# A change to a kernel

A Trainium2 kernel in raw Bass. Each change is traced through the code before it is run; then its result is given, and at the end why.

## The inputs

From the reference program:

~~~python
kernel_name = 'mk_perceiver_d2_seqx_r8_9fe096'
~~~

The reference program's inputs, by name, type and shape:

~~~text
x: float32 [32, 64, 512]
ctx_4096: float32 [32, 128, 512]
L0_xattn_Wq: float32 [1536, 512]
L0_xattn_Wk: float32 [384, 512]
L0_xattn_Wv: float32 [384, 512]
L0_xattn_Wo: float32 [512, 1536]
L0_attn_Wq: float32 [512, 512]
L0_attn_bq: float32 [512]
L0_attn_Wk: float32 [512, 512]
L0_attn_bk: float32 [512]
L0_attn_Wv: float32 [512, 512]
L0_attn_bv: float32 [512]
L0_attn_Wo: float32 [512, 512]
L0_attn_bo: float32 [512]
L0_ffn_gate_w: float32 [512, 8]
L0_ffn_up_w: float32 [512, 1024]
L0_ffn_down_w: float32 [1024, 512]
L0_ffn_fc1_w: float32 [512, 256]
L0_ffn_fc2_w: float32 [256, 512]
L0_ffn_expert_w: float32 [256, 256]
L0_ffn_ln_gamma: float32 [512]
L0_ffn_ln_beta: float32 [512]
L1_xattn_Wq: float32 [512, 4096]
L1_xattn_Wk: float32 [512, 512]
L1_xattn_Wv: float32 [512, 512]
L1_xattn_Wo: float32 [4096, 512]
L1_attn_Wq: float32 [512, 512]
L1_attn_Wk: float32 [512, 128]
L1_attn_Wv: float32 [512, 128]
L1_attn_Wo: float32 [512, 512]
L1_ffn_W: float32 [512, 512]
L1_ffn_b: float32 [512]
~~~

## The kernel

This version passes the check below. Parts that the changes do not touch are left out, as marked.

~~~python
from contextlib import ExitStack
import numpy as np
import concourse.bass as bass
from concourse import mybir
F32 = mybir.dt.float32
BF16 = mybir.dt.bfloat16
ALU = mybir.AluOpType
ACT = mybir.ActivationFunctionType
AX = mybir.AxisListType
P = 128
B, L, D = 32, 64, 512
S = 128
KC = D // P
NT = B * L // P
GB = 4
GT = GB * L // P
NG = B // GB
KV = 4
KEYS = S + L
EPS = 1e-5
HI, LO = 0, 1
# ... lines 22 to 29 left out
        self.scale = float(hd) ** -0.5
        self.fills = [("q", n) for n in range(self.nh // 2)] + [("kc", 0), ("kl", 0), ("vc", 0), ("vl", 0)]
        self.nf = len(self.fills)
# ... lines 33 to 37 left out
class Self:
    def __init__(self, name, rope):
        self.name, self.rope = name, rope
# ... lines 41 to 47 left out
        self.nf = len(self.fills)
        self.nrope = 3 if rope else 0
class Ffn:
    hidden, lat, experts = 1024, 256, 8
    fills = [("f", 0), ("u", 0), ("u", 1), ("u", 2), ("u", 3), ("e", 0), ("g", 0), ("g", 1)]
    nf = len(fills)
    chunks = [("up", 0, 2), ("up", 2, 2), ("fc1", 0, KC), ("gate", 0, KC), ("expert", 0, 2),
              ("fc2", 0, 2), ("down", 0, 4), ("down", 4, 4)]
A0 = Self("L0_attn", False)
A1 = Self("L1_attn", True)
F0 = Ffn()
# ... lines 59 to 64 stand in the diff
def build(nc, a, out, layers=6):
    ctx = ExitStack()
    with ctx:
        def sb(name, shape, dt):
            return ctx.enter_context(nc.sbuf_tensor(name, shape, dt))
        def sem(name):
            return ctx.enter_context(nc.semaphore(name))
        bank = [ctx.enter_context(nc.psum_tensor(f"bank{i}", [P, 512], F32)) for i in range(8)]
        proj_ps, score_ps, turn_ps, pv_ps, out_ps = bank[0:2], bank[2:4], bank[4:6], bank[6], bank[7]
        scratch = nc.dram_tensor("xn_scratch", (NT, P, 2, KC, P), BF16).ap()
        X = sb("X", [P, NT, D], F32)
        identf = sb("identf", [P, P], F32)
        neghalf = sb("neghalf", [P, PREP_T], F32)
        credit = sb("credit", [P, 8], F32)
        carrier = sb("carrier", [P, 8], F32)
        scales = sb("scales", [P, 4], F32)
        stats = sb("stats", [P, PREP_T, 6], F32)
        meanvar = sb("meanvar", [P, PREP_T, 2], F32)
        vareps = sb("vareps", [P, PREP_T], F32)
        rstd = sb("rstd", [P, PREP_T], F32)
        xn = sb("xn", [P, PREP_T, D], F32)
        xt = sb("xt", [P, 2, 2, KC, P], BF16)
        wstage = sb("wstage", [P, 2, 2048], F32)
        xg = sb("xg", [P, 2, GT, 2, KC, P], BF16)
        consts = sb("consts", [P, 8 + 64 + 128 + 64 + 64], F32)
        hmask, cmask, perm = consts[:, 0:8], consts[:, 8:72], consts[:, 72:200]
# ... lines 91 to 96 stand in the diff
        class Carve:
            def __init__(self):
                self.at = 0
            def __call__(self, shape, dt):
                n = int(np.prod(shape)) * (2 if dt == F32 else 1)
                ap = arena[:, self.at:self.at + n]
                self.at += n
                assert self.at <= ARENA, self.at
# ... lines 105 to 111 left out
        cv = Carve()
# ... lines 113 to 118 left out
        q = cv([2, 2, GB * 8 * L], BF16)
# ... lines 120 to 122 left out
        nbias = cv([4], F32)
        rowsum = cv([4], F32)
        rinv = cv([4], F32)
        probs = cv([4, KEYS], F32)
        pT1 = cv([2, 512], BF16)
        pT2 = cv([2, 2, 512], BF16)
# ... lines 129 to 147 stand in the diff
              "fc2": cv([2, 2, D], BF16), "down": cv([2, Ffn.hidden // P, D], BF16)}
        hT = cv([2, 2, 8, GT * P], BF16)
        fT = cv([2, 2, GT * P], BF16)
        eT = cv([2, 2, 2, GT * P], BF16)
        relu32, sq32 = cv([512], F32), cv([512], F32)
        logits, top8 = cv([2, 8], F32), cv([2, 8], F32)
# ... lines 154 to 157 left out
        cv = Carve()
# ... lines 159 to 166 left out
        q32 = cv([PREP_T, D], F32)
        xq = cv([PREP_T, D], BF16)
        xqT = cv([2, KC, P], BF16)
        yb, gl = cv([2, D], F32), cv([2, D], F32)
        names = ("x_in ident_set ident_ok const_ok x_out credits scratch_in "
                 "ln_stat ln_mv ln_var ln_rstd ln_xn "
# ... lines 173 to 179 stand in the diff
        sm = {n: sem(n) for n in names}
        w_in = [sem("w_in0"), sem("w_in1")]
        xg_in = [sem("xg_in0"), sem("xg_in1")]
        xt_out = [sem("xt_out0"), sem("xt_out1")]
        START = 1
        once = "x_in ident_set ident_ok const_ok x_out bias_in wt_in gb_in ctx_in wsum wsum_ps wm wt_ok".split()
# ... lines 186 to 188 left out
        def block_of(kind, c, **raised):
            plan.append((kind, dict(done), c))
            for n, k in raised.items():
                done[n] += k
        for n in range(layers):
            if n < 5:
                block_of("prep", None, ln_stat=NT // PREP_T, ln_mv=NT // PREP_T, ln_var=NT // PREP_T,
                         ln_rstd=NT // PREP_T, ln_xn=NT, proj_full=NT, proj_hi=NT, proj_free=NT)
            if n in (0, 3):
                c = X0 if n == 0 else X1
                f, j, t = KV * NG * c.nf, KV * B, KV * NT
                block_of("cross", c, proj_full=f, proj_hi=f, proj_free=f, s_full=j * c.sbanks, nmax=j,
                         nbias_ok=j, exp_ok=j, rinv_ok=j, p_ok=j, t_full=j, t_hi=j, t_free=j,
                         pv_full=j, pv_hi=j, pv_free=j, o_full=t, o_free=t, w_hi=KV * len(c.chunks),
                         w_free=KV * len(c.chunks), ctx_ok=KV * NG, xg=KV * NG, zero_ok=2)
# ... lines 204 to 211 stand in the diff
            if n == 2:
                c = F0
                f = NG * c.nf
                block_of("ffn0", c, proj_full=f, proj_hi=f, proj_free=f, h_hi=NG * 4, h_ok=NG * 4, gate_ok=NT,
                         o_full=NT, pv_full=NT, pv_free=NT, sh_ok=NT, y_stat=NT, y_mv=NT, y_var=NT,
                         y_rstd=NT, y_n=NT, y_g=NT, y_b=NT, x_ok=NT, w_hi=len(c.chunks), w_free=len(c.chunks), xg=NG)
            if n == 5:
                block_of("ffn1", None)
        def wchunk(c, part, name, i, n):
            hd = c.hd
            if name == "wq":
                w = wq[:, part, 0:KC * c.nh * hd].rearrange("p (k m) -> p k m", k=KC)
# ... lines 224 to 252 left out
        def slots(c, last):
            f = iter(range(c.nf)) if not last else iter(())
            per = [2, 2, 2, 2] if c.nf == 8 else [2, 2, 1, 1]
            order = []
            def fill():
# ... lines 258 to 278 left out
        def cross_loop(eng, c, head, step):
            with eng.Fori(0, KV) as kvh:
# ... lines 281 to 290 left out
                for par in (0, 1):
                    for what, n in slots(c, par == 1):
                        if what == "fill":
                            step(what, n, kvh * NG + (NG - 2 + par + 1), 1 - par)
                        else:
                            step(what, n, kvh * NG + (NG - 2 + par), par)
        def swdst(c, part, name, i, n):
            m = D if name in ("wq", "wo", "bv", "bo") else c.kvc * P
            return sw[name][:, part, i:i + n, 0:m], P, m
# ... lines 300 to 320 stand in the diff
            return order + [("fill", n, 1) for n in range(4, 8) if not last] + [("down", 1, 0)]
        def walk(eng, first, order, c, step):
            for what, n in first:
                step(what, n, 0, 0)
            with eng.Fori(0, NG // 2 - 1) as i:
                for par in (0, 1):
                    for what, n, ahead in order(c, False):
                        step(what, n, i * 2 + (par + ahead), (par + ahead) % 2)
            for par in (0, 1):
# ... lines 330 to 340 stand in the diff
        def xtile(t):
            return X[:, bass.ds(t, 1), :].rearrange("p o d -> p (o d)")
        def carry(eng, col):
            if eng is nc.gpsimd:
                eng.tensor_tensor(carrier[:, col:col + 1], neghalf[:, 0:1], neghalf[:, 0:1], ALU.mult)
            else:
                eng.memset(carrier[:, col:col + 1], 0.0)
        block = ctx.enter_context(nc.Block())
        @block.sync
        def _(sp):
# ... lines 351 to 355 left out
            sp.dma_start(X[:, :, :], a["x"].rearrange("(t p) d -> p t d", p=P)).then_inc(sm["x_in"], 16)
            sp.dma_start(consts[:, :], a["consts"]).then_inc(sm["bias_in"], 16)
            sp.dma_start(bqk[:, :, :], a["L0_attn_bqk"]).then_inc(sm["bias_in"], 16)
            def prep(t0):
                with sp.Fori(0, NT // PREP_T) as i:
                    for t in range(PREP_T):
                        slot = t % 2
                        sp.wait_ge(sm["proj_free"], 2 + t0["proj_full"] + i * PREP_T + (t + 1))
                        sp.dma_start(scratch[bass.ds(i * PREP_T + t, 1), :, :, :, :].rearrange("o p s k t -> p (o s k t)"),
                                     xt[:, slot].rearrange("p s k t -> p (s k t)")).then_inc(xt_out[slot], 16)
                for slot in (0, 1):
                    sp.wait_ge(xt_out[slot], 16 + 16 * (t0["ln_var"] - START + NT // PREP_T) * PREP_T // 2)
            def cross(t0, c):
# ... lines 369 to 376 left out
                def group_in(U, par, gi):
                    sp.wait_ge(sm["proj_full"], t0["proj_full"] - c.nf + U * c.nf)
# ... lines 379 to 387 left out
                with sp.Fori(0, KV) as h:
                    for n, (name, i, k) in enumerate(c.chunks):
                        slot = n % 2
                        _, rows, m = wchunk(c, HI, name, i, k)
# ... lines 392 to 396 left out
            def simple(t0, c, src, dst):
                for n, (name, i, k) in enumerate(c.chunks):
                    _, rows, m = dst(c, HI, name, i, k)
                    sp.wait_ge(sm["w_free"], t0["w_hi"] + (n + 1))
                    sp.dma_start(stage_of(n % 2, rows, k, m), src(name, i, k)).then_inc(w_in[n % 2], 16)
                with sp.Fori(0, NG // 2) as i:
                    for par in (0, 1):
                        sp.wait_ge(sm["proj_full"], t0["proj_full"] - c.nf + (i * 2 + par) * c.nf)
# ... lines 405 to 416 left out
            def ffn0(t0, c):
                sp.wait_ge(sm["o_full"], t0["o_full"])
                for n, t in (("gamma", gamma), ("beta", beta)):
                    sp.dma_start(t, a["L0_ffn_ln_" + n].rearrange("(o m) -> o m", o=1).to_broadcast([P, D])).then_inc(sm["gb_in"], 16)
                simple(t0, c, lambda n, i, k: a["L0_ffn_" + n + "_w"].rearrange("(k p) m -> p k m", p=P)[:, i:i + k, :], fwdst)
            def ffn1(t0):
# ... lines 423 to 426 left out
                sp.dma_start(brow, a["L1_ffn_b"].rearrange("(o m) -> o m", o=1).to_broadcast([P, D])).then_inc(sm["wt_in"], 16)
# ... lines 428 to 432 left out
                sp.wait_ge(sm["x_out"], 16 * NT)
# ... lines 434 to 440 left out
            if layers < 6:
                sp.wait_ge(sm["o_free"], 1 + done["o_free"])
                sp.wait_ge(sm["x_ok"], done["x_ok"])
                sp.dma_start(out.rearrange("(t p) d -> p t d", p=P), X[:, :, :]).then_inc(sm["x_out"], 16)
                sp.wait_ge(sm["x_out"], 16)
        @block.gpsimd
        def _(pool):
            pool.memset(neghalf[:, :], -0.5).then_inc(sm["ident_set"], 1)
            pool.memset(identf[:, :], 0.0).then_inc(sm["ident_set"], 1)
            pool.wait_ge(sm["ident_set"], 2)
            pool.affine_select(out=identf[:, :], in_=identf[:, :], compare_op=ALU.not_equal, fill=1.0,
                               base=0, pattern=[[-1, P]], channel_multiplier=1).then_inc(sm["ident_ok"], 1)
            pool.memset(row0[:, :], 0.0).then_inc(sm["ident_set"], 1)
            pool.wait_ge(sm["ident_set"], 3)
# ... lines 455 to 460 stand in the diff
                    pool.tensor_tensor(rstd[:, :], vareps[:, :], neghalf[:, :], ALU.pow).then_inc(sm["ln_rstd"], 1)
            def cross(t0, c):
                def ctx_split(U, par):
                    pool.wait_ge(sm["ctx_in"], 16 * (t0["ctx_ok"] - START) + U * 16 + 16)
                    pool.wait_ge(sm["proj_full"], t0["proj_full"] - c.nf + U * c.nf)
# ... lines 466 to 468 left out
                    pool.tensor_tensor(cT[:, par, LO], cstage[:, :, :], cT[:, par, HI], ALU.subtract).then_inc(sm["ctx_ok"], 1)
                def step(what, n, U, par):
                    J = t0["exp_ok"] + U * GB + n
                    pool.wait_ge(sm["nmax"], J + 1)
                    pool.tensor_tensor(nbias[:, 0:c.pairs], negmax[:, 0:c.pairs], scales[:, 0:c.pairs], ALU.mult).then_inc(sm["nbias_ok"], 1)
                    pool.wait_ge(sm["rinv_ok"], J + 1)
                    pool.tensor_tensor(probs[:, 0:c.pairs, :], probs[:, 0:c.pairs, :],
                                       rinv[:, 0:c.pairs].unsqueeze(2).to_broadcast([P, c.pairs, KEYS]), ALU.mult).then_inc(sm["p_ok"], 1)
                pool.wait_ge(sm["o_full"], t0["o_full"])
                pool.wait_ge(sm["x_ok"], t0["x_ok"])
                pool.memset(pT2.bitcast(F32), 0.0).then_inc(sm["zero_ok"], 1)
                pool.memset(scales[:, :], c.scale).then_inc(sm["zero_ok"], 1)
                pool.wait_ge(sm["zero_ok"], t0["zero_ok"] + 2)
                with pool.Fori(0, KV) as kvh:
# ... lines 483 to 488 left out
                    for par in (0, 1):
                        if par == 0:
                            ctx_split(kvh * NG + (NG - 1), 1)
                        for n in range(GB):
                            step("scores", n, kvh * NG + (NG - 2 + par), par)
            def self_(t0, c):
                pool.wait_ge(sm["o_full"], t0["o_full"])
                pool.memset(vx.bitcast(F32), 0.0).then_inc(sm["zero_ok"], 1)
                pool.wait_ge(sm["bias_in"], 32)
                def step(what, n, U, par):
                    if what == "fill" and c.fills[n][0] == "r":
                        m = c.fills[n][1]
                        N = t0["rope_ok"] + U * c.nrope + m
                        w = GT * P * (1 if m == 2 else 2)
                        pool.wait_ge(sm["rot_ok"], N + 1)
                        pool.tensor_tensor(rt1[:, 0:w], rt1[:, 0:w], rt2[:, 0:w], ALU.add).then_inc(sm["rope_ok"], 1)
# ... lines 505 to 516 stand in the diff
            def ffn0(t0, c):
                pool.wait_ge(sm["gb_in"], 32)
                def step(what, n, U, par):
                    if what == "fill" and c.fills[n][0] == "u":
                        m = c.fills[n][1]
                        pool.wait_ge(sm["h_hi"], t0["h_hi"] + U * 4 + (m + 1))
                        pool.tensor_tensor(hT[:, par, LO, 2 * m:2 * m + 2, :], sq32.rearrange("p (c t) -> p c t", c=2),
                                           hT[:, par, HI, 2 * m:2 * m + 2, :], ALU.subtract).then_inc(sm["h_ok"], 1)
                    if what == "down":
# ... lines 526 to 529 left out
                        pool.tensor_tensor(yn, yn, gamma, ALU.mult).then_inc(sm["y_g"], 1)
                        pool.wait_ge(sm["y_g"], N + 1)
                        pool.tensor_tensor(yn, yn, beta, ALU.add).then_inc(sm["y_b"], 1)
                        pool.wait_ge(sm["y_b"], N + 1)
                        pool.tensor_tensor(xtile(U * GT + n), xtile(U * GT + n), yn, ALU.add).then_inc(sm["x_ok"], 1)
                walk(pool, ffn_first(c), ffn_order, c, step)
            def ffn1(t0):
                pool.wait_ge(sm["o_full"], t0["o_full"])
                pool.memset(ones, 1.0).then_inc(sm["zero_ok"], 1)
                with pool.Fori(0, NT // PREP_T) as i:
# ... lines 540 to 543 left out
                    for t in range(PREP_T):
                        pool.tensor_tensor(xtile(i * PREP_T + t), xtile(i * PREP_T + t), xn[:, t, :], ALU.add).then_inc(sm["xz_ok"], 1)
# ... lines 546 to 553 left out
        def _(act):
            def prep(t0):
                with act.Fori(0, NT // PREP_T) as i:
                    for t in range(PREP_T):
                        f = i * PREP_T + t
                        slot = t % 2
                        act.wait_ge(sm["proj_full"], t0["proj_full"] + f + 1)
# ... lines 561 to 564 left out
                        act.activation(xt[:, slot, HI], bank[t % 2][:, :].rearrange("p (k t) -> p k t", k=KC), ACT.Copy).then_inc(sm["proj_hi"], 1)
            def cross(t0, c):
                def head(h):
                    act.wait_ge(sm["o_full"], t0["o_full"] + h * NT)
                    for n, (name, i, k) in enumerate(c.chunks):
                        slot = n % 2
                        dst, rows, m = wchunk(c, HI, name, i, k)
                        half = len(c.chunks) // 2
                        act.wait_ge(w_in[slot], 8 * (t0["w_hi"] - START) + h * (16 * half) + 16 * (n // 2 + 1))
                        act.activation(dst, stage_of(slot, rows, k, m), ACT.Copy).then_inc(sm["w_hi"], 1)
                def step(what, n, U, par):
                    J = U * GB + n + t0["exp_ok"]
                    if what == "fill":
                        src, dst = fill_io(c, c.fills[n], par, HI)(proj_ps[n % 2])
                        act.wait_ge(sm["proj_full"], t0["proj_full"] + U * c.nf + (n + 1))
                        act.activation(dst, src, ACT.Copy).then_inc(sm["proj_hi"], 1)
                    elif what == "scores":
                        act.wait_ge(sm["nbias_ok"], J + 1)
                        for j in range(c.pairs):
                            e = act.activation(probs[:, j, :], score_ps[j // 2][:, (j % 2) * KEYS:(j % 2 + 1) * KEYS],
                                               ACT.Exp, bias=nbias[:, j:j + 1], scale=c.scale,
                                               accum_out=rowsum[:, j:j + 1])
                        e.then_inc(sm["exp_ok"], 1)
                    elif what == "turn":
                        w = c.pairs * P
                        lo = 64 * (n % 2)
                        act.wait_ge(sm["t_full"], J + 1)
                        act.activation(pT1[:, HI, 0:w], turn_ps[0][:, 0:w], ACT.Copy)
                        act.activation(pT2[lo:lo + 64, n % 2, HI, 0:w], turn_ps[1][lo:lo + 64, 0:w], ACT.Copy).then_inc(sm["t_hi"], 1)
                    elif what == "pv":
                        act.wait_ge(sm["pv_full"], t0["pv_full"] + U * GB + (n + 1))
                        dst = att[0:c.hd, HI, 0:c.nh * P].rearrange("p (h t) -> p h t", h=c.nh)[:, :, 64 * (n % 2):64 * (n % 2) + 64]
                        act.activation(dst, pv_ps[0:c.hd, 0:c.nh * L].rearrange("p (h t) -> p h t", h=c.nh), ACT.Copy).then_inc(sm["pv_hi"], 1)
                act.wait_ge(sm["zero_ok"], t0["zero_ok"] + 2)
                cross_loop(act, c, head, step)
            def weights(t0, c, dst):
                act.wait_ge(sm["o_full"], t0["o_full"])
                act.wait_ge(sm["x_ok"], t0["x_ok"])
                for n, (name, i, k) in enumerate(c.chunks):
                    d, rows, m = dst(c, HI, name, i, k)
                    act.wait_ge(w_in[n % 2], 8 * (t0["w_hi"] - START) + 16 * (n // 2 + 1))
                    act.activation(d, stage_of(n % 2, rows, k, m), ACT.Copy).then_inc(sm["w_hi"], 1)
            def self_(t0, c):
                weights(t0, c, swdst)
                act.wait_ge(sm["zero_ok"], t0["zero_ok"] + 1)
                act.wait_ge(sm["bias_in"], 32)
                def step(what, n, U, par):
                    if what == "fill":
# ... lines 613 to 615 left out
                        if kind in "qk" and not c.rope:
                            act.wait_ge(sm["proj_full"], F)
# ... lines 618 to 621 left out
                            e.then_inc(sm["proj_hi"], 1)
                        elif kind in "qk":
                            w = GT * P * (2 if kind == "q" else 1)
                            act.wait_ge(sm["proj_full"], F)
                            act.activation(raw32[:, 0:w], ps[:, 0:w], ACT.Copy).then_inc(sm["proj_hi"], 1)
                        elif kind == "r":
                            w = GT * P * (1 if m == 2 else 2)
                            act.wait_ge(sm["rope_ok"], t0["rope_ok"] + U * c.nrope + (m + 1))
                            act.activation(rope_dst(m, par, HI), rt1[:, 0:w].rearrange("p (c t) -> p c t", t=GT * P),
                                           ACT.Copy).then_inc(sm["proj_hi"], 1)
                        else:
                            act.wait_ge(sm["proj_full"], F)
                            act.activation(sv[:, HI, m, 0:c.kvc * P], ps[:, 0:c.kvc * P], ACT.Copy).then_inc(sm["proj_hi"], 1)
                    elif what == "expand":
                        act.wait_ge(sm["proj_free"], 2 + t0["proj_full"] + U * c.nf + c.nf)
                        if n == 1:
                            act.wait_ge(sm["pv_full"], t0["pv_full"] + U * GT)
                        elif not (isinstance(U, int) and U == 0):
                            act.wait_ge(sm["pv_full"], t0["pv_full"] + U * GT - 1)
                        for b in range(2):
                            for j in range(2):
                                for part in (HI, LO):
                                    at = vx_at + ((n * 2 + part) * 2 + b) * KC * 4 * P + 64 * j
                                    dst = bass.AP(tensor=arena[:, :].tensor, offset=arena[64 * j:64 * j + 64, at:at + 1].offset,
                                                  ap=[[ARENA, 64], [4 * P, c.kvc], [P + HD, 4], [1, HD]])
                                    src = sv[64 * b:64 * b + 64, part, n, 0:c.kvc * P].rearrange("p (c j t d) -> p c j t d", j=2, t=4, d=HD)[:, :, j]
# ... lines 648 to 655 stand in the diff
                    elif what == "pve":
                        act.wait_ge(sm["pv_full"], t0["pv_full"] + U * GT + (n + 1))
                        act.activation(satt[:, HI], pv_ps[:, :].rearrange("p (c t) -> p c t", c=KC), ACT.Copy).then_inc(sm["pv_hi"], 1)
                walk(act, self_first(c), self_order, c, step)
            def ffn0(t0, c):
                weights(t0, c, fwdst)
                def step(what, n, U, par):
                    if what == "fill":
                        kind, m = c.fills[n]
                        ps = proj_ps[n % 2]
                        F = t0["proj_full"] + U * c.nf + (n + 1)
                        act.wait_ge(sm["proj_full"], F)
                        two = ps[:, :].rearrange("p (c t) -> p c t", c=2)
                        if kind == "u":
                            act.activation(relu32, ps[:, :], ACT.Relu).then_inc(sm["proj_hi"], 1)
                            act.wait_ge(sm["proj_free"], 2 + F)
                            act.activation(hT[:, par, HI, 2 * m:2 * m + 2, :], sq32.rearrange("p (c t) -> p c t", c=2),
                                           ACT.Copy).then_inc(sm["h_hi"], 1)
                        elif kind == "f":
                            act.activation(fT[:, HI], two, ACT.Copy).then_inc(sm["proj_hi"], 1)
                        elif kind == "e":
                            act.activation(eT[:, par, HI], two, ACT.Copy).then_inc(sm["proj_hi"], 1)
                        else:
                            act.activation(logits[:, m], ps[:, 0:8], ACT.Copy).then_inc(sm["proj_hi"], 1)
                    elif what == "down":
                        N = U * GT + n
                        act.wait_ge(sm["o_full"], t0["o_full"] + N + 1)
                        act.wait_ge(sm["pv_free"], 1 + t0["pv_full"] + N)
# ... lines 684 to 710 left out
        def _(dve):
# ... lines 712 to 745 left out
            def cross(t0, c):
                def head(h):
                    for n, (name, i, k) in enumerate(c.chunks):
                        slot = n % 2
                        hi, rows, m = wchunk(c, HI, name, i, k)
# ... lines 751 to 753 left out
                def step(what, n, U, par):
                    J = U * GB + n + t0["exp_ok"]
# ... lines 756 to 759 left out
                        dve.tensor_tensor(lo, src, hi, ALU.subtract).then_inc(sm["proj_free"], 1)
# ... lines 761 to 776 left out
                    elif what == "pv":
                        dve.wait_ge(sm["pv_hi"], t0["pv_hi"] + U * GB + (n + 1))
                        at = [att[0:c.hd, part, 0:c.nh * P].rearrange("p (h t) -> p h t", h=c.nh)[:, :, 64 * (n % 2):64 * (n % 2) + 64]
# ... lines 780 to 806 left out
            def weights(t0, c, dst):
                for n, (name, i, k) in enumerate(c.chunks):
                    hi, rows, m = dst(c, HI, name, i, k)
                    lo, _, _ = dst(c, LO, name, i, k)
                    dve.wait_ge(sm["w_hi"], t0["w_hi"] + (n + 1))
                    dve.tensor_tensor(lo, stage_of(n % 2, rows, k, m), hi, ALU.subtract).then_inc(sm["w_free"], 1)
            def self_(t0, c):
                weights(t0, c, swdst)
                dve.wait_ge(sm["bias_in"], 32)
                def step(what, n, U, par):
                    if what == "fill":
# ... lines 818 to 820 left out
                        if kind in "qk" and not c.rope:
                            dve.wait_ge(sm["proj_hi"], F)
# ... lines 823 to 828 left out
                            e.then_inc(sm["proj_free"], 1)
                        elif kind in "qk":
                            g = GB * (2 if kind == "q" else 1)
                            dve.wait_ge(sm["proj_hi"], F)
                            r = {"q": m, "k": 2}[kind]
                            dve.wait_ge(sm["rope_lo"], t0["rope_lo"] + U * c.nrope + r)
                            dve.tensor_tensor(rt1[:, 0:g * L].rearrange("p (g t) -> p g t", g=g), ps[:, 0:g * L].rearrange("p (g t) -> p g t", g=g),
                                              cos.unsqueeze(1).to_broadcast([P, g, L]), ALU.mult).then_inc(sm["proj_free"], 1)
                        elif kind == "r":
                            g = GB * (1 if m == 2 else 2)
                            dve.wait_ge(sm["proj_full"], F)
                            dve.tensor_tensor(rt2[:, 0:g * L].rearrange("p (g t) -> p g t", g=g), ps[:, 0:g * L].rearrange("p (g t) -> p g t", g=g),
                                              sin.unsqueeze(1).to_broadcast([P, g, L]), ALU.mult).then_inc(sm["proj_free"], 1)
                            dve.wait_ge(sm["proj_free"], 2 + F)
                            dve.memset(credit[:, 7:8], 0.0).then_inc(sm["rot_ok"], 1)
                        else:
                            dve.wait_ge(sm["proj_hi"], F)
# ... lines 846 to 873 stand in the diff
                        dve.reciprocal(sinv[:, s], ssum[:, s]).then_inc(sm["rinv_ok"], 1)
                    elif what == "turn":
                        dve.wait_ge(sm["t_hi"], t0["t_hi"] + U * UNITS + (n + 1))
                        dve.tensor_tensor(spT[:, n % 2, LO], turn_ps[n % 2][:, :], spT[:, n % 2, HI], ALU.subtract).then_inc(sm["t_free"], 1)
                    elif what == "pve":
                        dve.wait_ge(sm["pv_hi"], t0["pv_hi"] + U * GT + (n + 1))
                        dve.tensor_tensor(satt[:, LO], pv_ps[:, :].rearrange("p (c t) -> p c t", c=KC), satt[:, HI],
                                          ALU.subtract).then_inc(sm["pv_free"], 1)
                    elif what == "out":
                        dve.wait_ge(sm["o_full"], t0["o_full"] + U * GT + (n + 1))
                        dve.tensor_tensor(xtile(U * GT + n), out_ps[:, :], xtile(U * GT + n), ALU.add).then_inc(sm["o_free"], 1)
                walk(dve, self_first(c), self_order, c, step)
            def ffn0(t0, c):
                weights(t0, c, fwdst)
                def step(what, n, U, par):
                    if what == "fill":
# ... lines 890 to 892 left out
                        dve.wait_ge(sm["proj_hi"], F)
                        two = ps[:, :].rearrange("p (c t) -> p c t", c=2)
                        if kind == "u":
                            dve.wait_ge(sm["h_ok"], t0["h_ok"] + U * 4 + m)
                            dve.scalar_tensor_tensor(out=sq32, in0=ps[:, :], scalar=0.0, in1=relu32,
                                                     op0=ALU.max, op1=ALU.mult).then_inc(sm["proj_free"], 1)
                        elif kind == "f":
                            dve.tensor_tensor(fT[:, LO], two, fT[:, HI], ALU.subtract).then_inc(sm["proj_free"], 1)
                        elif kind == "e":
                            dve.tensor_tensor(eT[:, par, LO], two, eT[:, par, HI], ALU.subtract).then_inc(sm["proj_free"], 1)
                        else:
                            carry(dve, 1)
                            dve.max(top8[:, m], logits[:, m]).then_inc(sm["proj_free"], 1)
                            dve.wait_ge(sm["proj_free"], 2 + F)
                            dve.tensor_tensor(gsum[:, par, m:m + 1], top8[:, m, 0:1], top8[:, m, 1:2], ALU.add).then_inc(sm["gate_ok"], 1)
                    elif what == "down":
# ... lines 909 to 912 left out
                        dve.wait_ge(sm["pv_full"], t0["pv_full"] + N + 1)
                        dve.scalar_tensor_tensor(out=y32, in0=pv_ps[:, :], scalar=gsum[:, par, n:n + 1], in1=shared,
                                                 op0=ALU.mult, op1=ALU.add).then_inc(sm["pv_free"], 1)
                        dve.wait_ge(sm["pv_free"], 1 + t0["pv_full"] + N + 1)
# ... lines 917 to 921 left out
                        dve.tensor_scalar(yvar, ymv[:, 1:2], EPS, None, ALU.add).then_inc(sm["y_var"], 1)
# ... lines 923 to 926 left out
            def ffn1(t0):
# ... lines 928 to 943 left out
                with dve.Fori(0, NT // PREP_T) as i:
                    N = t0["ln_stat"] + i
                    at = [0]
                    def link_(ins):
                        at[0] += 1
                        ins.then_inc(sm["d1"], 1)
                        dve.wait_ge(sm["d1"], START + i * LINKS + at[0])
# ... lines 951 to 960 left out
                    dve.tensor_scalar(vareps[:, :], meanvar[:, :, 1], EPS, None, ALU.add).then_inc(sm["ln_var"], 1)
                    dve.wait_ge(sm["ln_rstd"], t0["ln_rstd"] + i + 1)
                    for t in range(PREP_T):
                        dve.tensor_scalar(xn[:, t, :], xtile(i * PREP_T + t), meanvar[:, t, 0:1], rstd[:, t:t + 1],
                                          ALU.subtract, ALU.mult).then_inc(sm["ln_xn"], 1)
# ... lines 966 to 968 left out
                    dve.tensor_scalar(rms_in, sumsq, 1.0 / D, EPS, ALU.mult, ALU.add).then_inc(sm["rms_in"], 1)
# ... lines 970 to 982 left out
                    for t in range(PREP_T):
# ... lines 984 to 986 left out
                        dve.scalar_tensor_tensor(out=yb[:, t % 2], in0=(pv_ps, out_ps)[t % 2][:, :], scalar=nfac[:, t:t + 1],
                                                 in1=brow, op0=ALU.mult, op1=ALU.add).then_inc(sm["y_free"], 1)
                    dve_out(i, 2)
                    dve_out(i, 3)
            def dve_out(i, t):
                dve.wait_ge(sm["gelu_ok"], START + i * PREP_T + (t + 1))
                dve.wait_ge(sm["xz_ok"], START + i * PREP_T + (t + 1))
                dve.tensor_tensor(xtile(i * PREP_T + t), xtile(i * PREP_T + t), gl[:, t % 2], ALU.add).then_inc(sm["xo_ok"], 1)
            for kind, t0, c in plan:
                if kind == "prep":
                    prep(t0)
                elif kind == "ffn1":
                    ffn1(t0)
                else:
# ... lines 1001 to 1007 stand in the diff
                for n, (s, m) in enumerate(PASSES):
                    mm = pe.matmul(ps, stat(s), mov(m), start=first and n == 0, stop=last and n == 2,
                                   skip_group_check=True)
                return mm
            def pe_start(t0):
                pe.wait_ge(sm["o_free"], 1 + t0["o_free"])
                pe.wait_ge(sm["pv_free"], 1 + t0["pv_free"])
                pe.wait_ge(sm["t_free"], 1 + t0["t_free"])
                pe.wait_ge(sm["sh_ok"], t0["sh_ok"])
            def prep(t0):
                with pe.Fori(0, NT // PREP_T) as i:
                    for t in range(PREP_T):
                        f = i * PREP_T + t
                        pe.wait_ge(sm["ln_xn"], t0["ln_xn"] + f + 1)
                        pe.wait_ge(sm["proj_free"], t0["proj_full"] + f + 1)
                        for k in range(KC):
                            mm = pe.transpose(bank[t % 2][:, k * P:(k + 1) * P], xn[:, t, k * P:(k + 1) * P], identf[:, :])
                        mm.then_inc(sm["proj_full"], 1)
            def cross(t0, c):
# ... lines 1027 to 1031 left out
                def step(what, n, U, par):
                    J = U * GB + n + t0["exp_ok"]
                    if what == "fill":
                        kind, m = c.fills[n]
                        ps = proj_ps[n % 2]
                        pe.wait_ge(sm["proj_free"], t0["proj_full"] + U * c.nf + (n + 1))
# ... lines 1038 to 1126 left out
            def self_(t0, c):
# ... lines 1128 to 1130 left out
                def step(what, n, U, par):
                    if what == "fill":
                        kind, m = c.fills[n]
                        ps = proj_ps[n % 2]
                        pe.wait_ge(sm["proj_free"], t0["proj_free"] + U * c.nf + (n + 1))
# ... lines 1136 to 1144 left out
                        elif kind == "r":
                            wd = GT * P * (1 if m == 2 else 2)
                            pe.wait_ge(sm["proj_hi"], t0["proj_hi"] + U * c.nf + n)
                            mm = pe.matmul(ps[:, 0:wd], perm, raw32[:, 0:wd], start=True, stop=True)
                        else:
                            for k in range(KC):
                                mm = product(ps[:, 0:kw], lambda s: xg[:, par, m, s, k, :], lambda s: sw["wv"][:, s, k, 0:kw],
                                             k == 0, k == KC - 1 and c.rope)
                            if not c.rope:
                                for s in (HI, LO):
                                    mm = pe.matmul(ps[:, :], row0[:, :], sw["bv"][:, s, 0, :], start=False, stop=s == LO,
                                                   skip_group_check=True)
# ... lines 1157 to 1169 stand in the diff
                                    at = ((ci * 2 + t) * 2 + j) * L
# ... lines 1171 to 1184 stand in the diff
                        pe.wait_ge(sm["t_free"], 2 + t0["t_free"] + U * UNITS + n)
                        if n % 4 == 0:
                            pe.wait_ge(sm["vx_ok"], t0["vx_ok"] + U * GT + (tile + 1))
                            pe.wait_ge(sm["pv_free"], t0["pv_free"] + U * GT + (tile + 1))
                        for ci in range(2):
                            at = (c0 + ci) * P + bt * L
                            for th in range(4):
                                kc = 0 if c.rope else c0 + ci
                                col = (ci * 4 + th) * L
                                mm = product(pv_ps[:, at:at + L], lambda s: vx[:, tile, s, bt, kc, th, :],
                                             lambda s: spT[:, n % 2, s, col:col + L], th == 0, th == 3)
                        if n % 4 == 3:
                            mm.then_inc(sm["pv_full"], 1)
                    elif what == "out":
# ... lines 1199 to 1203 left out
                        if not c.rope:
                            for s in (HI, LO):
                                mm = pe.matmul(out_ps[:, :], row0[:, :], sw["bo"][:, s, 0, :], start=False, stop=s == LO,
                                               skip_group_check=True)
                        mm.then_inc(sm["o_full"], 1)
                walk(pe, self_first(c), self_order, c, step)
            def ffn0(t0, c):
                pe_start(t0)
                pe.wait_ge(sm["w_free"], 2 + t0["w_hi"] + len(c.chunks))
                def step(what, n, U, par):
                    if what == "fill":
                        kind, m = c.fills[n]
                        ps = proj_ps[n % 2]
                        pe.wait_ge(sm["proj_free"], t0["proj_free"] + U * c.nf + (n + 1))
# ... lines 1218 to 1226 left out
                        elif kind == "e":
                            pe.wait_ge(sm["proj_free"], 2 + t0["proj_free"] + U * c.nf + 1)
# ... lines 1229 to 1286 left out
def _consts():
    p = np.arange(P)
    hmask = (p[:, None] // HD == np.arange(HPC)[None, :]).astype(np.float32)
    cmask = np.where(np.arange(L)[None, :] <= (p[:, None] % L), 0.0, -1e30).astype(np.float32)
# ... lines 1291 to 1339 left out
~~~

## The check

Each version is built for the chip and then run in the instruction-level simulator with its race detector on. The run must end, and the outputs must be finite and agree with the reference within bounds. A version can fail by a data race, a semaphore race, a deadlock, NaN or inf, wrong values, a read of memory that it has not written, or a refusal by the build. The simulator fills memory that was never written with NaN and refuses most reads of bytes that still belong to an earlier tile. The race detector takes semaphore waits and drains, with what follows from them, as order. Queue order serves between TensorE's matmuls and transposes, except in the row-tile case below; on another engine it does not order a compute instruction's write after an earlier compute instruction's read, whatever the distance. It also counts as data races, when nothing orders them, two engines on one PSUM bank and 32-partition quadrant, reads included; two matmuls from different row tiles of one tiling mode into one bank and quadrant; and two Pool instructions in which different Q7 cores both read or both write the same 16 partitions, the cores being counted from each operand's start partition. A wait on an engine's compute instruction covers its earlier compute instructions. Most reads of SBUF or PSUM bytes last written under another tensor's name are refused, padding included.

## Change 1, to the kernel above

~~~diff
--- before.py
+++ after.py
@@ -59,6 +59,7 @@
 HPC = 8
 HD = 16
 UNITS = 2 * GB
+SCB = 4
 ROUND = 1.5 * 2.0 ** 23
 X0 = Cross("L0_xattn", 16, 96)
 X1 = Cross("L1_xattn", 32, 128)
@@ -91,6 +92,7 @@
         cos, sin = consts[:, 200:264], consts[:, 264:328]
         row0 = sb("row0", [P, P], BF16)
         identb = sb("identb", [P, P], BF16)
+        maskb = sb("maskb", [P, L], BF16)
         bqk = sb("bqk", [P, 2, KC], F32)
         ARENA = 70144
         arena = sb("arena", [P, ARENA], BF16)
@@ -129,19 +131,20 @@
         att = cv([2, 8 * P], BF16)
         cv = Carve()
         sw = {n: cv([2, KC, D], BF16) for n in ("wq", "wk", "wv", "wo")}
+        shared_at = cv.at
         sw.update({n: cv([2, 1, D], BF16) for n in ("bv", "bo")})
+        cv.at = shared_at
+        raw32, rt1, rt2 = cv([512], F32), cv([512], F32), cv([512], F32)
         vx_at = cv.at
         vx = cv([2, 2, 2, KC, 4, P], BF16)
         qm = cv([2, 2, KC, 2, HPC, L], BF16)
         sq = cv([2, 2, KC, GT * P], BF16)
         sk = cv([2, 2, KC, GT * P], BF16)
         sv = cv([2, GT, D], BF16)
-        sc = cv([2, HPC, L], F32)
+        sc = cv([SCB, HPC, L], F32)
         spT = cv([2, 2, 512], BF16)
         satt = cv([2, KC, P], BF16)
-        smax, ssum, sinv = cv([2, 8], F32), cv([2, 8], F32), cv([2, 8], F32)
-        raw32, rt1 = cv([512], F32), cv([512], F32)
-        rt2 = cv([512], F32)
+        smax, ssum, sinv = cv([SCB, 8], F32), cv([SCB, 8], F32), cv([SCB, 8], F32)
         cv = Carve()
         fw = {"up": cv([2, KC, Ffn.hidden], BF16), "fc1": cv([2, KC, Ffn.lat], BF16),
               "gate": cv([2, KC, Ffn.experts], BF16), "expert": cv([2, 2, Ffn.lat], BF16),
@@ -173,7 +176,7 @@
                  "w_hi w_free ctx_in ctx_hi ctx_ok "
                  "proj_full proj_hi proj_free s_full s_free nmax nbias_ok exp_ok rinv_ok p_ok "
                  "t_full t_hi t_free pv_full pv_hi pv_free o_full o_free "
-                 "bias_in masked summed qm_ok vx_ok rope_ok rope_lo zero_ok rot_ok "
+                 "bias_in shifted summed qm_ok qlo_ok vx_ok rope_ok rope_lo zero_ok rot_ok "
                  "h_hi h_ok gate_max gate_ok sh_ok y_stat y_mv y_var y_rstd y_n y_g y_b x_ok gb_in "
                  "wt_in wsum wsum_ps wm wround wt_ok sumsq_ok rms_in rms_ok d1 v1 v2 xq_ok "
                  "q_turn q_evac y_full y_free gelu_ok xz_ok xo_ok").split()
@@ -204,8 +207,8 @@
             if n in (1, 4):
                 c = A0 if n == 1 else A1
                 f, j = NG * c.nf, NG * UNITS
-                block_of("self", c, proj_full=f, proj_hi=f, proj_free=f, s_full=j, masked=j, nmax=j, summed=j,
-                         nbias_ok=j, exp_ok=j, rinv_ok=j, p_ok=j, t_full=j, t_hi=j, t_free=j,
+                block_of("self", c, proj_full=f, proj_hi=f, proj_free=f, s_full=j, nmax=j, summed=j, shifted=j,
+                         qlo_ok=NT, exp_ok=j, rinv_ok=j, p_ok=j, t_full=j, t_hi=j, t_free=j,
                          pv_full=NT, pv_hi=NT, pv_free=NT, o_full=NT, o_free=NT, w_hi=len(c.chunks),
                          w_free=len(c.chunks), xg=NG, qm_ok=NT, vx_ok=NT,
                          rope_ok=NG * c.nrope, rot_ok=NG * c.nrope, rope_lo=NG * c.nrope, zero_ok=1)
@@ -300,21 +303,29 @@
         def fwdst(c, part, name, i, n):
             return fw[name][:, part, i:i + n, :], P, fw[name].shape[-1]
         def self_order(c, last):
-            order = [("expand", 1, 0)]
+            order = []
             at = {0: [0], 1: [1, 2], 2: [3], 3: [4, 5], 4: [6], 5: [7]} if c.nf == 8 else {n: [n] for n in range(6)}
+            def ahead(what, n):
+                if n < UNITS:
+                    order.append((what, n, 0))
+                elif not last:
+                    order.append((what, n - UNITS, 1))
             for u in range(UNITS):
-                if u < UNITS - 1:
-                    order.append(("scores", u + 1, 0))
-                elif not last:
-                    order += [("expand", 0, 1), ("scores", 0, 1)]
+                if u == 0:
+                    order.append(("expand", 1, 0))
+                elif u == UNITS - 2 and not last:
+                    order.append(("expand", 0, 1))
+                if u:
+                    ahead("scores", u + 2)
                 if not last:
                     order += [("fill", f, 1) for f in at.get(u, [])]
-                order.append(("sum", u, 0))
+                ahead("sum", u + 1)
                 if u:
                     order.append(("pv", u - 1, 0))
                 if u == UNITS // 2:
                     order += [("pve", 0, 0), ("out", 0, 0)]
                 order.append(("turn", u, 0))
+            ahead("scores", UNITS + 2)
             return order + [("pv", UNITS - 1, 0), ("pve", 1, 0), ("out", 1, 0)]
         def ffn_order(c, last):
             order = [("fill", n, 1) for n in range(4) if not last] + [("down", 0, 0)]
@@ -330,11 +341,24 @@
                 for what, n, ahead in order(c, par == 1):
                     step(what, n, NG - 2 + par + ahead, (par + ahead) % 2)
         def self_first(c):
-            return [("fill", n) for n in range(c.nf)] + [("expand", 0), ("scores", 0)]
+            return [("fill", n) for n in range(c.nf)] + [("expand", 0)] + [("scores", n) for n in range(3)] + [("sum", 0)]
         def ffn_first(c):
             return [("fill", n) for n in range(c.nf)]
         def rope_dst(m, par, part):
             return sk[:, par, part, 0:1, :] if m == 2 else sq[:, par, part, 2 * m:2 * m + 2, :]
+        def spread(eng, t0, c, n, U, par, part):
+            eng.wait_ge(sm["proj_free"], 2 + t0["proj_full"] + U * c.nf + c.nf)
+            if c.rope:
+                eng.wait_ge(sm["rope_lo"], t0["rope_lo"] + U * c.nrope + c.nrope)
+            if n == 1:
+                eng.wait_ge(sm["pv_full"], t0["pv_full"] + U * GT)
+            elif not (isinstance(U, int) and U == 0):
+                eng.wait_ge(sm["pv_full"], t0["pv_full"] + U * GT - 1)
+            for h in range(HPC):
+                e = eng.tensor_tensor(qm[:, n, part, :, :, h, :],
+                                      sq[:, par, part, :, n * P:(n + 1) * P].rearrange("p c (b t) -> p c b t", b=2),
+                                      hmask[:, h:h + 1].unsqueeze(2).unsqueeze(3).to_broadcast([P, KC, 2, L]), ALU.mult)
+            return e
         def unit(u):
             b, half = divmod(u, 2)
             return b, b // 2, b % 2, 2 * half
@@ -455,6 +479,8 @@
             pool.memset(row0[0:1, :], 1.0).then_inc(sm["ident_ok"], 1)
             pool.wait_ge(sm["ident_ok"], 1)
             pool.tensor_copy(identb[:, :], identf[:, :]).then_inc(sm["ident_ok"], 1)
+            pool.wait_ge(sm["bias_in"], 32)
+            pool.tensor_copy(maskb[:, :], cmask).then_inc(sm["ident_ok"], 1)
             def prep(t0):
                 with pool.Fori(0, NT // PREP_T) as i:
                     pool.wait_ge(sm["ln_var"], t0["ln_var"] + i + 1)
@@ -505,12 +531,10 @@
                         pool.wait_ge(sm["proj_hi"], t0["proj_full"] + U * c.nf + (n + 1))
                         hi, lo = (rope_dst(m, par, x) for x in (HI, LO))
                         pool.tensor_tensor(lo, rt1[:, 0:w].rearrange("p (c t) -> p c t", t=GT * P), hi, ALU.subtract).then_inc(sm["rope_lo"], 1)
-                    if what == "scores":
-                        Q, s = t0["exp_ok"] + U * UNITS + n, n % 2
-                        pool.wait_ge(sm["nmax"], Q + 1)
-                        pool.tensor_tensor(sc[:, s], sc[:, s], smax[:, s].unsqueeze(2).to_broadcast([P, HPC, L]), ALU.add).then_inc(sm["nbias_ok"], 1)
+                    if what == "expand":
+                        spread(pool, t0, c, n, U, par, LO).then_inc(sm["qlo_ok"], 1)
                     if what == "sum":
-                        Q, s = t0["exp_ok"] + U * UNITS + n, n % 2
+                        Q, s = t0["exp_ok"] + U * UNITS + n, n % SCB
                         pool.wait_ge(sm["rinv_ok"], Q + 1)
                         pool.tensor_tensor(sc[:, s], sc[:, s], sinv[:, s].unsqueeze(2).to_broadcast([P, HPC, L]), ALU.mult).then_inc(sm["p_ok"], 1)
                 walk(pool, self_first(c), self_order, c, step)
@@ -648,8 +672,8 @@
                                     e = act.activation(dst, src, ACT.Copy)
                         e.then_inc(sm["vx_ok"], 1)
                     elif what == "scores":
-                        act.wait_ge(sm["nbias_ok"], t0["exp_ok"] + U * UNITS + (n + 1))
-                        act.activation(sc[:, n % 2], sc[:, n % 2], ACT.Exp, scale=HD ** -0.5).then_inc(sm["exp_ok"], 1)
+                        act.wait_ge(sm["shifted"], t0["shifted"] + U * UNITS + (n + 1))
+                        act.activation(sc[:, n % SCB], sc[:, n % SCB], ACT.Exp, scale=HD ** -0.5).then_inc(sm["exp_ok"], 1)
                     elif what == "turn":
                         act.wait_ge(sm["t_full"], t0["t_full"] + U * UNITS + (n + 1))
                         act.activation(spT[:, n % 2, HI], turn_ps[n % 2][:, :], ACT.Copy).then_inc(sm["t_hi"], 1)
@@ -846,28 +870,16 @@
                             dve.tensor_tensor(sv[:, LO, m, 0:c.kvc * P], ps[:, 0:c.kvc * P], sv[:, HI, m, 0:c.kvc * P],
                                               ALU.subtract).then_inc(sm["proj_free"], 1)
                     elif what == "expand":
-                        dve.wait_ge(sm["proj_free"], 2 + t0["proj_full"] + U * c.nf + c.nf)
-                        if c.rope:
-                            dve.wait_ge(sm["rope_lo"], t0["rope_lo"] + U * c.nrope + c.nrope)
-                        if n == 1:
-                            dve.wait_ge(sm["pv_full"], t0["pv_full"] + U * GT)
-                        elif not (isinstance(U, int) and U == 0):
-                            dve.wait_ge(sm["pv_full"], t0["pv_full"] + U * GT - 1)
-                        for part in (HI, LO):
-                            for h in range(HPC):
-                                e = dve.tensor_scalar(qm[:, n, part, :, :, h, :],
-                                                      sq[:, par, part, :, n * P:(n + 1) * P].rearrange("p c (b t) -> p c b t", b=2),
-                                                      hmask[:, h:h + 1], None, ALU.mult)
-                        e.then_inc(sm["qm_ok"], 1)
+                        spread(dve, t0, c, n, U, par, HI).then_inc(sm["qm_ok"], 1)
                     elif what == "scores":
-                        Q, s = t0["exp_ok"] + U * UNITS + n, n % 2
+                        Q, s = t0["exp_ok"] + U * UNITS + n, n % SCB
                         dve.wait_ge(sm["s_full"], t0["s_full"] + U * UNITS + (n + 1))
-                        dve.tensor_tensor(sc[:, s], score_ps[s][:, :].rearrange("p (g k) -> p g k", g=HPC),
-                                          cmask.unsqueeze(1).to_broadcast([P, HPC, L]), ALU.add).then_inc(sm["masked"], 1)
-                        dve.wait_ge(sm["masked"], t0["masked"] + U * UNITS + (n + 1))
-                        dve.tensor_reduce(smax[:, s], sc[:, s], AX.X, ALU.max, negate=True).then_inc(sm["nmax"], 1)
+                        rows = score_ps[n % 2][:, :].rearrange("p (g k) -> p g k", g=HPC)
+                        dve.tensor_reduce(smax[:, s], rows, AX.X, ALU.max, negate=True).then_inc(sm["nmax"], 1)
+                        dve.wait_ge(sm["nmax"], t0["nmax"] + U * UNITS + (n + 1))
+                        dve.tensor_tensor(sc[:, s], rows, smax[:, s].unsqueeze(2).to_broadcast([P, HPC, L]), ALU.add).then_inc(sm["shifted"], 1)
                     elif what == "sum":
-                        Q, s = t0["exp_ok"] + U * UNITS + n, n % 2
+                        Q, s = t0["exp_ok"] + U * UNITS + n, n % SCB
                         dve.wait_ge(sm["exp_ok"], Q + 1)
                         dve.tensor_reduce(ssum[:, s], sc[:, s], AX.X, ALU.add).then_inc(sm["summed"], 1)
                         dve.wait_ge(sm["summed"], t0["summed"] + U * UNITS + (n + 1))
@@ -1001,7 +1013,7 @@
                     {"cross": cross, "self": self_, "ffn0": ffn0}[kind](t0, c)
         @block.tensor
         def _(pe):
-            pe.wait_ge(sm["ident_ok"], 3)
+            pe.wait_ge(sm["ident_ok"], 4)
             pe.wait_ge(sm["bias_in"], 32)
             pe.wait_ge(sm["const_ok"], 1)
             def product(ps, stat, mov, first, last):
@@ -1157,13 +1169,15 @@
                         mm.then_inc(sm["proj_full"], 1)
                     elif what == "scores":
                         _, tile, bt, c0 = unit(n)
-                        pe.wait_ge(sm["nmax"], t0["nmax"] + U * UNITS + n - 1)
+                        pe.wait_ge(sm["shifted"], t0["shifted"] + U * UNITS + n - 1)
                         if n % 4 == 0:
                             pe.wait_ge(sm["qm_ok"], t0["qm_ok"] + U * GT + (tile + 1))
+                            pe.wait_ge(sm["qlo_ok"], t0["qlo_ok"] + U * GT + (tile + 1))
                             pe.wait_ge(sm["proj_free"], 2 + t0["proj_free"] + U * c.nf + c.nf)
                             if c.rope:
                                 pe.wait_ge(sm["rope_lo"], t0["rope_lo"] + U * c.nrope + c.nrope)
                         tok = (tile * 2 + bt) * L
+                        pe.matmul(score_ps[n % 2][:, :], identb[:, :], maskb[:, :].unsqueeze(1).to_broadcast([P, HPC, L]), start=True, stop=False, skip_group_check=True)
                         for ci in range(2):
                             for t in range(2):
                                 for j in range(2):
@@ -1171,14 +1185,14 @@
                                     kc = 0 if c.rope else c0 + ci
                                     mm = product(score_ps[n % 2][:, at:at + L],
                                                  lambda s: qm[:, tile, s, c0 + ci, bt, 4 * j + 2 * t:4 * j + 2 * t + 2, :].rearrange("p h t -> p (h t)"),
-                                                 lambda s: sk[:, par, s, kc, tok:tok + L], True, True)
+                                                 lambda s: sk[:, par, s, kc, tok:tok + L], False, True)
                         mm.then_inc(sm["s_full"], 1)
                     elif what == "turn":
                         pe.wait_ge(sm["p_ok"], t0["p_ok"] + U * UNITS + (n + 1))
                         pe.wait_ge(sm["t_free"], t0["t_free"] + U * UNITS + n)
                         for g in range(4):
                             mm = pe.transpose(turn_ps[n % 2][:, g * P:(g + 1) * P],
-                                              sc[:, n % 2, 2 * g:2 * g + 2, :].rearrange("p g k -> p (g k)"), identf[:, :])
+                                              sc[:, n % SCB, 2 * g:2 * g + 2, :].rearrange("p g k -> p (g k)"), identf[:, :])
                         mm.then_inc(sm["t_full"], 1)
                     elif what == "pv":
                         _, tile, bt, c0 = unit(n)
~~~

### Trace

1. The hunks in order.
- `SCB = 4`: new slot count.
- `maskb` [P, 64] BF16: new SBUF tensor, 128 bytes per partition.
- Arena: `raw32, rt1, rt2` now start at `shared_at`, over `bv`/`bo`. `sc, smax, ssum, sinv` go from 2 to 4 slots.
- Names: `masked` becomes `shifted`, and `qlo_ok` is added.
- Self `block_of`: `masked=j` and `nbias_ok=j` leave, `shifted=j` and `qlo_ok=NT` come.
- `self_order`/`self_first`: scores run further ahead, and sums one unit ahead.
- `spread`: masked queries into `qm`, HI on DVE and LO on Pool.
- Pool: `maskb` copy. The self scores step is removed, and sum uses `n % SCB`.
- ACT: exp waits `shifted`. DVE: max straight from PSUM, then the shift.
- PE: `ident_ok` 4, a mask matmul opens `score_ps[n % 2]`, and the products accumulate.

2. Space. Arena elements: weights 16384; three 1024 buffers give 19456; `vx` 35840; `qm` 52224; `sq` 56320; `sk` 60416; `sv` 62464; `sc` 66560; `spT` 68608; `satt` 69632; three of 64 give 69824. The limit is 70144, so it fits. For SBUF, with `PREP_T` 4 (its line is left out; `dve_out(i, 3)` implies it): X 32768, identf 512, the small tensors through `rstd` 256, xn 8192, xt 4096, wstage 16384, xg 8192, consts 1312, row0 and identb 512, maskb 128, bqk 32, arena 140288. The total is 212672 bytes. The Trainium skill's SBUF page gives 224 KiB less 16 KiB of scratch, 212992. It fits by a small margin, 64 bytes smaller if the four 16-byte tensors are padded to 32.

3. Is `maskb` written before use? Pool waits `bias_in` 32 (both 16-increment loads), then copies with an `ident_ok` increment. The increments are affine_select, row0, identb and maskb, so four, and PE waits for 4. The value -1e30 is finite in BF16, and 0 times it is 0. Closed.

4. Does the accumulation hold? The opening matmul has `start=True` over all 512 columns and 128 partitions. The Trainium skill's PSUM page says such a matmul clears the bank's bits, then overwrites and sets them; later matmuls without the flag add. Each product has M = 2*64 = 128 and covers 64 columns at one of eight offsets. The mask is added once everywhere. The moving operand has 8*64 = 512 elements against a 512-column output.

5. Is the score bank free? Scores n waits `shifted` at base + U*8 + n - 1, so unit n-2 has been shifted. That DVE instruction follows the reduce of the same bank, so both reads are covered. The shift has one PSUM input and waits `nmax` for its own unit before reading `smax`.

6. Order of steps. First: scores 0, 1, 2, sum 0. u=0: expand 1, sum 1, turn 0. u=1: scores 3, sum 2, pv 0, turn 1. u=2: scores 4, sum 3, pv 1, turn 2. u=6: expand 0', scores 0', sum 7, pv 5, turn 6. u=7: scores 1', sum 0', pv 6, turn 7. Then scores 2', pv 7. Does scores 4 overwrite slot 0 while turn 0 reads it? Turn 0 precedes scores 4 on PE, and DVE waits `s_full` of scores 4, so turn 0 is covered. Scores 0' reuses unit 4's slot after turn 4, and scores 2' reuses unit 6's after turn 6. `sinv` slot reuse is covered by `p_ok`, turn, `s_full`. `ssum` reuse is covered through `shifted` and `exp_ok`, as the older reciprocal precedes the newer shift on DVE.

7. Does `spread` race? Writers go to disjoint parts. `qm` tile 0 is read by units 0 to 3; the last read is scores 3 at u=1, before pv 3, which `U * GT - 1` awaits. Tile 1 waits for both `pv_full` of the previous group. PE waits `qm_ok` and `qlo_ok` at units 0 and 4. The reuse of `sq` two groups later is ordered after Pool's read through `qlo_ok`, PE and `proj_full`. All operands are [P, 4, 2, 64] in SBUF. No race here.

8. Overlay of `raw32` on `bv`/`bo`: the bias matmuls run only under `not c.rope`, and `raw32` is used only with rope. Whether the rope block's chunks load `bv`/`bo` is decided in left-out lines 41 to 47.

9. Removed waits and increments. `nbias_ok` was incremented by Pool in self and raised by j in the plan; both are gone. Who else waits on it? The cross block on ACT has `J = U * GB + n + t0["exp_ok"]` and `act.wait_ge(sm["nbias_ok"], J + 1)`. This base is `exp_ok`, not `nbias_ok`. Does `exp_ok` still match `nbias_ok`?

10. Counts, relative to the common start. Block n=0 (cross X0) adds j = KV*B = 4*32 = 128 to both, and the two agree there, so X0 passes. Block n=1 (self A0) adds NG*UNITS = 8*8 = 64 to `exp_ok`, and now 0 to `nbias_ok`. Block n=2 adds neither. At n=3 (cross X1) the base `t0["exp_ok"]` is 192, while `nbias_ok` stands at 128.

11. First trip of X1, U=0, n=0. Pool waits `nmax` at 193, which self still raises, so DVE's first max satisfies it. Pool computes `nbias` and takes `nbias_ok` to 129. It then waits `rinv_ok` at `J + 1` = 193, which stands at 192. ACT waits `nbias_ok` at 193 and sees 129, so it never issues the Exp. `exp_ok` stays at 192. The printed ACT step issues this Exp only after that wait, and the row sums come from its `accum_out`, so the reciprocals behind `rinv_ok` cannot follow. Pool cannot reach its next increment.

12. Could anything supply the missing 64? The common start value cancels. Lines 186 to 188 set up `done` and are unchanged. The other cross semaphores indexed by `exp_ok` (`nmax`, `rinv_ok`, `p_ok`, `t_full`, `t_hi`, `t_free`) are still raised by j in self. Only `nbias_ok` lost step. Running two units deep cannot bridge a gap of 64, because Pool itself stops after one increment.

13. Weighing. The self block's new slots, bank reuse and query split are ordered, and the margin in SBUF is thin but positive. The certain fault is the stale base in the cross block: with `layers=6` the second cross block stops at its first exp, on every schedule. The run is forecast to hang there, after X0, A0 and the feed-forward block have passed.

Verdict before the run: it deadlocks (chance of passing: 3 in 100).

### Result

The version deadlocked.

~~~text
DeadlockException: Deadlock detected!
simulate(): machine quiescent with 15 timeline(s) still parked — deadlock:
  Core 0: PL waits for DVE, DVE waits for ACT, ACT waits for PL.
  The program has branches, so an instruction said to be still to come may never run.
  Core 0: PL is stuck at I-1575 (TensorTensor, kernel.py:501): rinv_ok (Sem125) is 193 and must be >= 194. DVE I-5994 (Reciprocal, kernel.py:793) would add 1, but DVE is stuck at it; 47 more instructions would add to it.
  Core 0: DVE is stuck at I-5994 (Reciprocal, kernel.py:793): exp_ok (Sem124) is 193 and must be >= 194. ACT I-3280 (Activation, kernel.py:608) would add 1, but comes 3 instructions after I-3277, where ACT is stuck; 47 more instructions would add to it.
  Core 0: ACT is stuck at I-3277 (Activation, kernel.py
~~~

## Trying a fix

Steps 9 to 11 found this fault: DVE needs exp_ok 194 and Pool rinv_ok 194, both at 193, behind ACT. The message is cut at ACT, so its Exp wait on nbias_ok is inferred. A repair can give that wait nbias_ok's own base.

~~~diff
--- before.py
+++ after.py
@@ -604,5 +604,5 @@
                         act.activation(dst, src, ACT.Copy).then_inc(sm["proj_hi"], 1)
                     elif what == "scores":
-                        act.wait_ge(sm["nbias_ok"], J + 1)
+                        act.wait_ge(sm["nbias_ok"], t0["nbias_ok"] + U * GB + n + 1)
                         for j in range(c.pairs):
                             e = act.activation(probs[:, j, :], score_ps[j // 2][:, (j % 2) * KEYS:(j % 2 + 1) * KEYS],
~~~

The plan raises nbias_ok by 128 in each cross block and nowhere else, as Pool now does, so ACT's wait follows the real count in X1 and is unchanged in X0. No bytes or increments are added. Two risks remain: a left-out cross line may wait on nbias_ok with the exp_ok base, and the rope block A1, with raw32 over bv and bo, had not been reached. Both seem less likely than a pass. Chance of passing: 86 in 100.

The patched version passed the check.

The run bears out the inference that the cut message left open: ACT was held by its `nbias_ok` wait with the `exp_ok` base. It also shows that neither left-out cross lines nor the rope block A1 brings a further fault in the simulator; the patched version was not run on a chip. The one-line patch cures the fault: it adds no other wait or increment and gives up no part of the change. The printed lines show no second wait on `nbias_ok` to mend.

## Why change 1 failed

The deciding rule comes from the code: a wait's target must be one that its own semaphore's increments can reach, so a base borrowed from another semaphore serves only while the two counts agree. Before the change the borrowed `exp_ok` base was right, because self block A0 raised `nbias_ok` and `exp_ok` equally. A chip would hang too, as the Trainium skill's page on debugging hangs lists unsatisfiable semaphore waits as a cause of hangs (not run).

The trace in hindsight. Steps 9 to 11 decided it. Their counts are relative to the start value 1, so each stands one below the message's. The patched version passes, which settles for the simulator the thin SBUF fit of step 2, the accumulation over the mask in step 4, and the slot and `qm` reuse of steps 5 to 7. Step 8 left open whether the rope block loads `bv`/`bo` over `raw32`, because those lines are left out; the pass shows no fault there.

To carry over. When a change removes a semaphore's increments from one block, look at every wait on that semaphore in the other blocks and check whether its base is that semaphore's own count or another's that only used to advance equally.
